# On-chip replication of the scale, zero-point and bias rows, with the row loads moved earlier and shortened

A Trainium2 kernel in raw Bass, reviewed for correctness before it was run.

## The reference

~~~python
import numpy as np
import jax
import jax.numpy as jnp
def _softmax(x, axis=-1):
    return jax.nn.softmax(x, axis=axis)
def _gelu(x):
    return jax.nn.gelu(x, approximate=True)
def _silu(x):
    return jax.nn.silu(x)
def _sigmoid(x):
    return jax.nn.sigmoid(x)
def _layernorm(x, axis=-1, eps=1e-05):
    m = jnp.mean(x, axis=axis, keepdims=True)
    v = jnp.var(x, axis=axis, keepdims=True)
    return (x - m) / jnp.sqrt(v + eps)
def _scatter_add(tgt, idx, src, axis=0):
    return tgt.at[idx].add(src)
def _segment_sum(src, seg, n):
    return jax.ops.segment_sum(src, seg, n)
kernel_name = 'mk_adaln_ffn_d1_seqx_r4_6cd185'
def setup_inputs(seed: int=0):
    np.random.seed(seed)
    _w = jnp.asarray
    def _rec_inputs():
        import jax
        import jax.numpy as jnp
        _rk = jax.random.key(seed)
        x = -7.109e-05 + 0.9999 * jax.random.normal(jax.random.fold_in(_rk, 1), (64, 64, 1024), jnp.float32)
        _lenS = 64 - jax.random.randint(jax.random.fold_in(_rk, 7), (64,), 0, max(1, 64 // 4) + 1, jnp.int32)
        _lenS2 = 64 - jax.random.randint(jax.random.fold_in(_rk, 8), (64,), 0, max(1, 64 // 4) + 1, jnp.int32)
        itok_B_0_15 = jax.random.randint(jax.random.fold_in(_rk, 11), (64,), 0, 16, jnp.int32)
        return (x, itok_B_0_15)
    x, itok_B_0_15 = _rec_inputs()
    def _L0_cond_setup():
        import jax, jax.numpy as jnp
        import numpy as np
        NUM_CONDITIONS = 16
        IN_CH = 64
        OUT_CH = 64
        B = 64
        T = 1024
        key = jax.random.key(seed)
        k_x, k_w, k_c = jax.random.split(key, 3)
        x = jax.random.normal(k_x, (B, IN_CH, T), dtype=jnp.float32)
        bound = float(np.sqrt(6.0 / IN_CH))
        weights = jax.random.uniform(k_w, (NUM_CONDITIONS, IN_CH, OUT_CH), dtype=jnp.float32, minval=-bound, maxval=bound)
        condition = jax.random.randint(k_c, (B,), 0, NUM_CONDITIONS, dtype=jnp.int64)
        return {'x': x, 'weights': weights, 'condition': condition}
    _L0_cond_all = _L0_cond_setup()
    _L0_cond_in = {k: v for k, v in _L0_cond_all.items() if k in ('weights',)}
    del _L0_cond_all
    def _L0_ffn_setup():
        import jax, jax.numpy as jnp
        import numpy as np
        IN_FEATURES = 1024
        def _dequantize(qweight, scale, zero_point):
            N, K_packed = qweight.shape
            groups = K_packed // 3
            p = qweight.reshape(N, groups, 3)
            v0 = p[:, :, 0] & 63
            v1 = p[:, :, 0] >> 6 & 63
            v2 = p[:, :, 1] & 63
            v3 = p[:, :, 2] & 63
            unpacked = jnp.stack([v0, v1, v2, v3], axis=2).reshape(N, groups * 4)
            unpacked = unpacked[:, :IN_FEATURES]
            return (unpacked.astype(jnp.float32) - zero_point) * scale
        key = jax.random.key(seed)
        k1, k2, k3, k4, k5 = jax.random.split(key, 5)
        x = jax.random.normal(k1, (8, 512, 1024), dtype=jnp.float32)
        qweight = jax.random.randint(k2, (1024, 768), 0, 1024, dtype=jnp.int32)
        weight_scale = jax.random.uniform(k3, (1024, 1), dtype=jnp.float32) * 0.02 + 0.001
        weight_zero_point = jax.random.uniform(k4, (1024, 1), dtype=jnp.float32) * 63.0
        bias = jax.random.normal(k5, (1024,), dtype=jnp.float32)
        return {'x': x, 'qweight': qweight, 'weight_scale': weight_scale, 'weight_zero_point': weight_zero_point, 'bias': bias}
    _L0_ffn_all = _L0_ffn_setup()
    _L0_ffn_in = {k: v for k, v in _L0_ffn_all.items() if k in ('qweight', 'weight_scale', 'weight_zero_point', 'bias')}
    del _L0_ffn_all
    return {'x': x, 'itok_B_0_15': itok_B_0_15, 'L0_cond_weights': _L0_cond_in['weights'], 'L0_ffn_qweight': _L0_ffn_in['qweight'], 'L0_ffn_weight_scale': _L0_ffn_in['weight_scale'], 'L0_ffn_weight_zero_point': _L0_ffn_in['weight_zero_point'], 'L0_ffn_bias': _L0_ffn_in['bias']}
def reference(x, itok_B_0_15, L0_cond_weights, L0_ffn_qweight, L0_ffn_weight_scale, L0_ffn_weight_zero_point, L0_ffn_bias):
    import jax
    import jax.numpy as jnp
    def _L0_cond_ref(x, weights, condition):
        import jax, jax.numpy as jnp
        import numpy as np
        NUM_CONDITIONS = 16
        IN_CH = 64
        OUT_CH = 64
        B = 64
        T = 1024
        W = weights[condition]
        return jnp.einsum('bct,bcd->bdt', x, W)
    def _L0_ffn_ref(x, qweight, weight_scale, weight_zero_point, bias):
        import jax, jax.numpy as jnp
        import numpy as np
        IN_FEATURES = 1024
        def _dequantize(qweight, scale, zero_point):
            N, K_packed = qweight.shape
            groups = K_packed // 3
            p = qweight.reshape(N, groups, 3)
            v0 = p[:, :, 0] & 63
            v1 = p[:, :, 0] >> 6 & 63
            v2 = p[:, :, 1] & 63
            v3 = p[:, :, 2] & 63
            unpacked = jnp.stack([v0, v1, v2, v3], axis=2).reshape(N, groups * 4)
            unpacked = unpacked[:, :IN_FEATURES]
            return (unpacked.astype(jnp.float32) - zero_point) * scale
        w = _dequantize(qweight, weight_scale, weight_zero_point)
        return jnp.einsum('bsk,nk->bsn', x, w) + bias
    x = x + _L0_ffn_ref(_L0_cond_ref(x, L0_cond_weights, itok_B_0_15), L0_ffn_qweight, L0_ffn_weight_scale, L0_ffn_weight_zero_point, L0_ffn_bias)
    return x
_drawn_inputs = setup_inputs
def setup_inputs(seed=0):
    import zlib
    import numpy as np
    out = dict(_drawn_inputs(seed))
    spreads = {}
    factors = {}
    for name, (base, spread) in spreads.items():
        noise = np.random.default_rng([zlib.crc32(name.encode()), seed]).standard_normal(out[name].shape)
        drawn = base * np.exp(spread * noise) if base else spread * noise
        out[name] = jnp.asarray(drawn.astype(out[name].dtype))
    for name, factor in factors.items():
        out[name] = (out[name] * factor).astype(out[name].dtype)
    return out
~~~

## The kernel before

This version passed the check below.

~~~python
from contextlib import ExitStack
import concourse.bass as bass
from concourse import mybir
ALU = mybir.AluOpType
ACT = mybir.ActivationFunctionType
F32 = mybir.dt.float32
F32R = mybir.dt.float32r
BF16 = mybir.dt.bfloat16
I32 = mybir.dt.int32
I16 = mybir.dt.int16
P = 128
WARMUP = 9
QCENTER = 32.0
QMASK = 63
QBITS = 6
def adaln_ffn(nc: bass.Bass, x, cond, weights, qweight, scale, zero, bias, out):
    B, C, K = x.shape
    NCOND, _, S = weights.shape
    N, KP = qweight.shape
    assert C == S == P // 2 and N == K
    G = KP // 3
    KT = K // P
    NT = N // P
    H = 2
    NH = N // H
    TILES = B // 2
    RING = 4
    TRIPS = TILES // RING
    assert TILES % RING == 0
    x_rows = x.rearrange("b c k -> (b c) k")
    out_rows = out.rearrange("b s n -> (b s) n")
    with ExitStack() as ctx:
        def sb(name, shape, dt):
            return ctx.enter_context(nc.sbuf_tensor(name, shape, dt))
        def psum(name, shape, dt):
            return ctx.enter_context(nc.psum_tensor(name, shape, dt))
        def sem(name):
            return ctx.enter_context(nc.semaphore(name))
        ids = sb("ids", [1, B], I32)
        x_sb = sb("x_sb", [P, RING, K], F32)
        w_sb = sb("w_sb", [P, RING, S], F32)
        y_hi = sb("y_hi", [P, RING, KT, P], F32R)
        y_lo = sb("y_lo", [P, RING, KT, P], F32R)
        qT = sb("qT", [P, KT, N], F32R)
        q_raw = sb("q_raw", [P, NT, KP], I32)
        q_int = sb("q_int", [P, 4, G, 4], I16)
        ident = sb("ident", [P, P], BF16)
        scale_bc = sb("scale_bc", [P, N], F32)
        bias_bc = sb("bias_bc", [P, N], F32)
        zs_bc = sb("zs_bc", [P, N], F32)
        xsum = sb("xsum", [P, RING], F32)
        ysum = sb("ysum", [P, RING], F32)
        warm = sb("warm", [P, 512], BF16)
        junk = sb("junk", [P, 2, K], BF16)
        resid = sb("resid", [P, RING, N], F32)
        o_sb = sb("o_sb", [P, RING, N], F32)
        y_ps = psum("y_ps", [P, 3, 2, KT, S], F32)
        o_ps = psum("o_ps", [P, H, NH], F32)
        def y_bank(slot, half):
            return y_ps[:, slot, half, :, :].rearrange("p t r -> p (t r)")
        def as_bits(bank):
            return bank.bitcast(BF16).rearrange("p (t n) -> p t n", t=KT)
        o_banks = [o_ps[:, h, :] for h in range(H)]
        free_banks = [y_bank(2, half) for half in range(2)]
        y_banks = [[y_bank(slot, half) for half in range(2)] for slot in range(3)]
        y_banks.append([y_bank(0, 0), o_banks[1]])
        y_banks = [[bank.rearrange("p (t r) -> p t r", t=KT) for bank in pair] for pair in y_banks]
        sum_banks = [o_banks[0], y_bank(0, 1)]
        first_bank = y_bank(1, 0)
        second_quarter = free_banks[1][:, 2 * P:NH]
        qt_banks = [as_bits(free_banks[0]), as_bits(o_banks[1])]
        last_pieces = [(o_ps[:, 1, 0:NH // 2], NH, NH // 2),
                       (y_bank(0, 0)[:, 0:NH // 2], NH + NH // 2, NH // 2)]
        ids_loaded = sem("ids_loaded")
        x_loaded = [sem(f"x_loaded{s}") for s in range(RING)]
        w_loaded = [sem(f"w_loaded{s}") for s in range(RING)]
        q_loaded = [sem(f"q_loaded{n}") for n in range(NT)]
        scale_loaded = sem("scale_loaded")
        zero_loaded = sem("zero_loaded")
        bias_loaded = sem("bias_loaded")
        blank_ready = sem("blank_ready")
        ident_ready = sem("ident_ready")
        left_copied = sem("left_copied")
        left_scaled = sem("left_scaled")
        zs_ready = sem("zs_ready")
        q_part = sem("q_part")
        qt_ps_ready = sem("qt_ps_ready")
        qt_ready = sem("qt_ready")
        warm_ready = sem("warm_ready")
        y_ps_ready = sem("y_ps_ready")
        y_hi_ready = sem("y_hi_ready")
        y_lo_ready = sem("y_lo_ready")
        xsum_ready = sem("xsum_ready")
        ysum_ps_ready = sem("ysum_ps_ready")
        ysum_ready = [sem(f"ysum_ready{half}") for half in range(2)]
        xbias_ready = sem("xbias_ready")
        mixes_begun = sem("mixes_begun")
        sums_begun = sem("sums_begun")
        fourth_begun = sem("fourth_begun")
        resid_ready = sem("resid_ready")
        o_ps_ready = [sem(f"o_ps_ready{h}") for h in range(H)]
        scaled = [sem(f"scaled{h}") for h in range(H)]
        o_ready = [sem(f"o_ready{h}") for h in range(H)]
        o_stored = [[sem(f"o_stored{h}_{s}") for s in range(RING)] for h in range(H)]
        block = ctx.enter_context(nc.Block())
        def x_arrived(eng, j, i):
            eng.wait_ge(x_loaded[j % RING], (i + j // RING + 1) * 16)
        def load_q(eng, n):
            eng.dma_start(q_raw[:, n, :], qweight[n * P:(n + 1) * P, :]).then_inc(q_loaded[n], 16)
        def load_row(eng, dst, src, s):
            eng.dma_start(dst, src.partition_broadcast(P)).then_inc(s, 16)
        def load_w_half(eng, slot, half, entry):
            rows = slice(half * S, (half + 1) * S)
            eng.dma_start(w_sb[rows, slot, :],
                          weights[bass.ds(entry, 1), :, :].rearrange("a c s -> (a c) s")
                          ).then_inc(w_loaded[slot], 16)
        def pick(eng, at):
            return eng.value_load(ids[0:1, bass.ds(at, 1)], min_val=0, max_val=NCOND - 1)
        @block.sync
        def _(sp):
            def load_x(j, i):
                t = i * RING + j
                sp.dma_start(x_sb[:, j % RING, :],
                             x_rows[bass.ds(t * P, P), :]).then_inc(x_loaded[j % RING], 16)
            def load_w(j, i):
                t = i * RING + j
                picked = [pick(sp, t * 2 + half) for half in range(2)]
                for half in range(2):
                    load_w_half(sp, j % RING, half, picked[half])
            def reload(j, i):
                old = i * RING + j - RING + 1
                sp.wait_ge(y_ps_ready, old * 2)
                sp.wait_ge(ysum_ps_ready, old * 2)
                sp.wait_ge(xsum_ready, old)
                sp.wait_ge(xbias_ready, old)
                load_x(j, i)
                load_w(j, i)
            def store(j, i, h):
                t = i * RING + j
                sp.wait_ge(o_ready[h], t + 1)
                sp.dma_start(out_rows[bass.ds(t * P, P), h * NH:(h + 1) * NH],
                             o_sb[:, j, h * NH:(h + 1) * NH]).then_inc(o_stored[h][j], 16)
            def store_last():
                t = TILES - 1
                store(t % RING, t // RING, 0)
                for n, (_, col, width) in enumerate(last_pieces):
                    sp.wait_ge(o_ready[1], t + 1 + n)
                    sp.dma_start(out_rows[t * P:(t + 1) * P, col:col + width],
                                 o_sb[:, t % RING, col:col + width]).then_inc(o_stored[1][t % RING], 16)
            sp.dma_start(ids[:], cond.rearrange("(a b) -> a b", a=1)).then_inc(ids_loaded, 16)
            load_x(0, 0)
            sp.wait_ge(ids_loaded, 16)
            load_w_half(sp, 0, 0, pick(sp, 0))
            load_x(1, 0)
            load_w(1, 0)
            for n in (4, 6):
                load_q(sp, n)
            for j in range(2, RING):
                load_x(j, 0)
                load_w(j, 0)
            load_row(sp, scale_bc[:], scale.rearrange("n a -> (n a)"), scale_loaded)
            load_row(sp, zs_bc[:], zero.rearrange("n a -> (n a)"), zero_loaded)
            load_row(sp, bias_bc[:], bias, bias_loaded)
            for j in range(RING):
                reload(j + RING, 0)
            for j in range(RING):
                if j == RING - 1:
                    sp.wait_ge(y_ps_ready, 4 * RING)
                for h in range(H):
                    store(j, 0, h)
            with sp.Fori(1, TRIPS - 1) as i:
                for j in range(RING):
                    reload(j + RING, i)
                for j in range(RING):
                    for h in range(H):
                        store(j, i, h)
            for j in range(RING - 1):
                for h in range(H):
                    store(j, TRIPS - 1, h)
            store_last()
            for h in range(H):
                for s in range(RING):
                    stores = TRIPS + (len(last_pieces) - 1) * (h == 1 and s == RING - 1)
                    sp.wait_ge(o_stored[h][s], 16 * stores)
        @block.tensor
        def _(pe):
            def wait_mix(j, i):
                t = i * RING + j
                x_arrived(pe, j, i)
                pe.wait_ge(w_loaded[j % RING], (i + j // RING + 1) * 32)
                if not isinstance(t, int) or t >= 2:
                    pe.wait_ge(y_lo_ready, (t - 1) * 2)
            def mix(j, banks):
                slot = j % RING
                Q = P // 2
                for kt in range(KT):
                    for part in range(2):
                        for half in range(2):
                            rows = slice(half * C, (half + 1) * C)
                            k0 = kt * P + part * Q
                            last = nc.tensor.matmul(banks[half][part * Q:(part + 1) * Q, kt, :],
                                                    x_sb[rows, slot, k0:k0 + Q], w_sb[rows, slot, :],
                                                    start=True, stop=True)
                            if kt == KT - 1 and part == 1:
                                last.then_inc(y_ps_ready, 1)
            q_cols = q_int[:, :, :, :].rearrange("p n g j -> p n (g j)").bitcast(BF16)
            def transpose_q(n):
                pe.wait_ge(q_part, 3 * (n + 1))
                if n >= 2:
                    pe.wait_ge(qt_ready, n - 1)
                for kt in range(KT):
                    last = nc.tensor.transpose(qt_banks[n % 2][:, kt, :], q_cols[:, n % 4, kt * P:(kt + 1) * P],
                                               ident[:])
                last.then_inc(qt_ps_ready, 1)
            def wait_linear(j, i, h):
                t = i * RING + j
                if h == 0:
                    pe.wait_ge(y_lo_ready, t * 2 + 2)
                if not isinstance(t, int) or t >= 1:
                    pe.wait_ge(scaled[h], t)
            def linear(j, i, h):
                wait_linear(j, i, h)
                products(o_ps[:, h, :], h * NH, NH, j % RING).then_inc(o_ps_ready[h], 1)
            def products(bank, col, width, slot, kts=range(KT), parts=(y_hi, y_lo)):
                for kt in kts:
                    for part in parts:
                        last = nc.tensor.matmul(bank, part[:, slot, kt, :], qT[:, kt, col:col + width],
                                                start=(kt == 0 and part is y_hi),
                                                stop=(kt == KT - 1 and part is y_lo))
                return last
            def sum_y(j, banks):
                slot = j % RING
                for half in range(2):
                    rows = slice(half * C, (half + 1) * C)
                    place = (half + j) % 2
                    nc.tensor.matmul(banks[half][place * S:(place + 1) * S, slot:slot + 1], w_sb[rows, slot, :],
                                     xsum[rows, slot:slot + 1], start=True, stop=True).then_inc(ysum_ps_ready, 1)
            def mixes(i):
                pe.wait_ge(ysum_ready[1], i)
                pe.sem_inc(mixes_begun, 1)
                for j in range(RING - 1):
                    mix(j, y_banks[j])
                pe.wait_ge(scaled[1], i * RING)
                pe.wait_ge(y_lo_ready, i * RING * 2 + 1)
                pe.sem_inc(fourth_begun, 1)
                mix(3, y_banks[3])
                pe.wait_ge(y_lo_ready, i * RING * 2 + 2)
                pe.sem_inc(sums_begun, 1)
                for j in range(RING):
                    sum_y(j, sum_banks)
            def linears(i):
                pe.wait_ge(y_lo_ready, i * RING * 2 + 3)
                products(first_bank, 0, NH, 0).then_inc(o_ps_ready[0], 1)
                pe.wait_ge(y_lo_ready, (i + 1) * RING * 2)
                linear(0, i, 1)
                pe.wait_ge(ysum_ready[0], i + 1)
                for j in (1, 2):
                    for h in range(H):
                        linear(j, i, h)
            def finish_group(i):
                linear(-1, i, 0)
                pe.wait_ge(scaled[1], i * RING - 1)
                for kt in range(KT):
                    if kt >= KT - RING:
                        slot = kt - (KT - RING)
                        pe.wait_ge(w_loaded[slot], (i + 1) * 32)
                        pe.wait_ge(xsum_ready, i * RING + slot + 1)
                    if kt == KT - 1:
                        pe.wait_ge(scaled[0], i * RING)
                    last = products(o_banks[1], NH, NH, RING - 1, range(kt, kt + 1))
                last.then_inc(o_ps_ready[1], 1)
            def keep_warm(times):
                for _ in range(times):
                    nc.tensor.matmul(free_banks[1], warm[:, 0:P], warm[:], start=True, stop=True)
            def left_half(kts):
                return products(o_ps[:, 0, :], 0, NH, 1, kts)
            def first_quarter(part):
                return products(o_ps[:, 0, 0:2 * P], 0, 2 * P, 0, parts=(part,))
            pe.wait_ge(warm_ready, 1)
            keep_warm(WARMUP)
            pe.wait_ge(ident_ready, 1)
            transpose_q(0)
            keep_warm(2)
            wait_mix(0, 0)
            mix(0, y_banks[0])
            transpose_q(1)
            transpose_q(2)
            pe.wait_ge(qt_ready, 2)
            pe.wait_ge(y_hi_ready, 2)
            first_quarter(y_hi)
            pe.wait_ge(y_lo_ready, 2)
            first_quarter(y_lo).then_inc(o_ps_ready[0], 1)
            transpose_q(3)
            wait_mix(1, 0)
            mix(1, y_banks[1])
            pe.wait_ge(qt_ready, 4)
            products(second_quarter, 2 * P, NH - 2 * P, 0).then_inc(o_ps_ready[0], 1)
            transpose_q(4)
            transpose_q(5)
            pe.wait_ge(left_copied, 1)
            pe.wait_ge(y_lo_ready, 4)
            left_half(range(0, KT // 2))
            transpose_q(6)
            left_half(range(KT // 2, KT)).then_inc(o_ps_ready[0], 1)
            transpose_q(7)
            for j in (2, 3):
                wait_mix(j, 0)
                mix(j, y_banks[j - 2])
            pe.wait_ge(qt_ready, 7)
            pe.wait_ge(scaled[0], 1)
            pe.wait_ge(xsum_ready, RING)
            for j in range(RING):
                sum_y(j, free_banks)
            pe.wait_ge(qt_ready, NT)
            linear(0, 0, 1)
            for half in range(2):
                pe.wait_ge(ysum_ready[half], 1)
            products(free_banks[0], NH, NH, 1).then_inc(o_ps_ready[1], 1)
            linear(2, 0, 0)
            pe.wait_ge(scaled[1], 1)
            products(o_banks[1], NH, NH, 2).then_inc(o_ps_ready[1], 1)
            with pe.Fori(1, TRIPS) as i:
                finish_group(i)
                mixes(i)
                linears(i)
            linear(-1, TRIPS, 0)
            pe.wait_ge(scaled[1], TILES - 1)
            for bank, col, width in last_pieces:
                products(bank, col, width, RING - 1).then_inc(o_ps_ready[1], 1)
        @block.scalar
        def _(act):
            def sum_x(j, i):
                x_arrived(act, j, i)
                if not isinstance(i, int) or i * RING + j >= RING:
                    act.wait_ge(ysum_ps_ready, (i * RING + j - RING + 1) * 2)
                if not isinstance(i, int) or i * RING + j >= 2:
                    act.wait_ge(xsum_ready, i * RING + j - 1)
                nc.scalar.activation(junk[:, j % 2, :], x_sb[:, j % RING, :], ACT.Copy,
                                     accum_out=xsum[:, j % RING:j % RING + 1]).then_inc(xsum_ready, 1)
            def high(j, i, banks, halves=range(2)):
                t = i * RING + j
                for half in halves:
                    act.wait_ge(y_ps_ready, t * 2 + half + 1)
                    cols = slice(half * S, (half + 1) * S)
                    nc.scalar.activation(y_hi[:, j % RING, :, cols], banks[half],
                                         ACT.Copy).then_inc(y_hi_ready, 1)
            def copy_sums(half, banks, i):
                rows = slice(half * C, (half + 1) * C)
                act.wait_ge(ysum_ps_ready, (i + 1) * 2 * RING)
                for odd in range(2):
                    place = (half + odd) % 2
                    last = nc.scalar.activation(ysum[rows, odd:RING:2],
                                                banks[half][place * S:(place + 1) * S, odd:RING:2],
                                                ACT.Copy, scale=-1.0)
                last.then_inc(ysum_ready[half], 1)
            def place_q(n):
                act.wait_ge(qt_ps_ready, n + 1)
                nc.scalar.activation(qT[:, :, n * P:(n + 1) * P], qt_banks[n % 2].bitcast(I16), ACT.Copy,
                                     bias=-QCENTER).then_inc(qt_ready, 1)
            for n in range(2):
                load_q(act, n)
            act.wait_ge(warm_ready, 1)
            nc.scalar.activation(junk[:, 1, 0:1], warm[:, 0:1], ACT.Copy)
            act.wait_ge(ids_loaded, 16)
            load_w_half(act, 0, 1, pick(act, 1))
            for n in (2, 3, 5, 7):
                load_q(act, n)
            place_q(0)
            high(0, 0, y_banks[0], range(1))
            place_q(1)
            place_q(2)
            sum_x(0, 0)
            place_q(3)
            high(1, 0, y_banks[1])
            sum_x(1, 0)
            place_q(4)
            place_q(5)
            sum_x(2, 0)
            place_q(6)
            sum_x(3, 0)
            place_q(7)
            high(2, 0, y_banks[0])
            for half in range(2):
                copy_sums(half, free_banks, 0)
            high(3, 0, y_banks[1])
            for j in range(RING):
                sum_x(j + RING, 0)
            def step(i, sums=True):
                for j in range(RING - 1):
                    high(j, i, y_banks[j])
                act.wait_ge(resid_ready, i * RING)
                for half in range(2):
                    copy_sums(half, sum_banks, i)
                high(RING - 1, i, y_banks[RING - 1])
                if sums:
                    for j in range(RING):
                        sum_x(j + RING, i)
            with act.Fori(1, TRIPS - 1) as i:
                step(i)
            step(TRIPS - 1, sums=False)
        @block.vector
        def _(dve):
            def unpack_q(n):
                dve.wait_ge(q_loaded[n], 16)
                words = q_raw[:, n, :].bitcast(I16).rearrange("p (g w e) -> p g w e", w=3, e=2)
                to = q_int[:, n % 4, :, :]
                if n >= 4:
                    dve.wait_ge(qt_ps_ready, n - 3)
                nc.vector.tensor_scalar(to[:, :, 0], words[:, :, 0, 0], QMASK, None,
                                        ALU.bitwise_and).then_inc(q_part, 1)
                nc.vector.tensor_scalar(to[:, :, 1], words[:, :, 0, 0], QBITS, QMASK,
                                        ALU.logical_shift_right, ALU.bitwise_and).then_inc(q_part, 1)
                nc.vector.tensor_scalar(to[:, :, 2:4], words[:, :, 1:3, 0], QMASK, None,
                                        ALU.bitwise_and).then_inc(q_part, 1)
            def low(j, i, banks):
                t = i * RING + j
                for half in range(2):
                    dve.wait_ge(y_hi_ready, t * 2 + half + 1)
                    cols = slice(half * S, (half + 1) * S)
                    nc.vector.tensor_tensor(y_lo[:, j % RING, :, cols], banks[half],
                                            y_hi[:, j % RING, :, cols].bitcast(F32),
                                            ALU.subtract).then_inc(y_lo_ready, 1)
            def residual(j, i):
                t = i * RING + j
                dve.wait_ge(xbias_ready, t + 1)
                for half in range(2):
                    dve.wait_ge(ysum_ready[half], i + 1)
                nc.vector.scalar_tensor_tensor(resid[:, j % RING, :], zs_bc[:], ysum[:, j % RING:j % RING + 1],
                                               resid[:, j % RING, :], ALU.mult, ALU.add).then_inc(resid_ready, 1)
            def scale_out(j, i, h, bank=None):
                t = i * RING + j
                cols = slice(h * NH, (h + 1) * NH)
                dve.wait_ge(o_ps_ready[h], t + 1 + (h == 0))
                if not isinstance(i, int) or i:
                    dve.wait_ge(o_stored[h][j], i * 16)
                    if j == 0 and h == 0:
                        bank = first_bank
                nc.vector.tensor_tensor(o_sb[:, j, cols], o_banks[h] if bank is None else bank, scale_bc[:, cols],
                                        ALU.mult).then_inc(scaled[h], 1)
            def add_residual(j, i, h):
                t = i * RING + j
                cols = slice(h * NH, (h + 1) * NH)
                dve.wait_ge(scaled[h], t + 1)
                dve.wait_ge(resid_ready, t + 1)
                nc.vector.tensor_tensor(o_sb[:, j, cols], o_sb[:, j, cols],
                                        resid[:, j % RING, cols], ALU.add).then_inc(o_ready[h], 1)
            def finish(j, i, h):
                scale_out(j, i, h)
                add_residual(j, i, h)
            nc.vector.memset(warm[:], 0.0).then_inc(warm_ready, 1)
            for n in range(3):
                unpack_q(n)
            dve.wait_ge(y_ps_ready, 2)
            dve.wait_ge(y_hi_ready, 1)
            nc.vector.tensor_copy(y_hi[:, 0, :, S:2 * S], y_banks[0][1]).then_inc(y_hi_ready, 1)
            low(0, 0, y_banks[0])
            unpack_q(3)
            dve.wait_ge(o_ps_ready[0], 1)
            nc.vector.tensor_copy(o_sb[:, 0, 0:2 * P], o_ps[:, 0, 0:2 * P]).then_inc(left_copied, 1)
            unpack_q(4)
            unpack_q(5)
            low(1, 0, y_banks[1])
            dve.wait_ge(o_ps_ready[0], 2)
            nc.vector.tensor_copy(o_sb[:, 0, 2 * P:NH], second_quarter).then_inc(scaled[0], 1)
            unpack_q(6)
            unpack_q(7)
            dve.wait_ge(scale_loaded, 16)
            dve.wait_ge(left_copied, 1)
            dve.wait_ge(scaled[0], 1)
            nc.vector.tensor_tensor(o_sb[:, 0, 0:NH], o_sb[:, 0, 0:NH], scale_bc[:, 0:NH],
                                    ALU.mult).then_inc(left_scaled, 1)
            dve.wait_ge(zero_loaded, 16)
            nc.vector.scalar_tensor_tensor(zs_bc[:], zs_bc[:], QCENTER, scale_bc[:],
                                           ALU.subtract, ALU.mult).then_inc(zs_ready, 1)
            scale_out(1, 0, 0)
            low(2, 0, y_banks[0])
            low(3, 0, y_banks[1])
            scale_out(0, 0, 1)
            dve.wait_ge(zs_ready, 1)
            residual(0, 0)
            scale_out(1, 0, 1, free_banks[0])
            residual(1, 0)
            residual(2, 0)
            scale_out(2, 0, 0)
            residual(3, 0)
            dve.wait_ge(left_scaled, 1)
            for h in range(H):
                add_residual(0, 0, h)
            scale_out(2, 0, 1)
            for j in (1, 2):
                for h in range(H):
                    add_residual(j, 0, h)
            for h in range(H):
                finish(3, 0, h)
            with dve.Fori(1, TRIPS - 1) as i:
                for j in range(RING):
                    low(j, i, y_banks[j])
                for j in range(RING):
                    residual(j, i)
                    for h in range(H):
                        finish(j, i, h)
            for j in range(RING):
                low(j, TRIPS - 1, y_banks[j])
            for j in range(RING - 1):
                residual(j, TRIPS - 1)
                for h in range(H):
                    finish(j, TRIPS - 1, h)
            residual(RING - 1, TRIPS - 1)
            finish(RING - 1, TRIPS - 1, 0)
            t = TILES - 1
            dve.wait_ge(o_stored[1][t % RING], (TRIPS - 1) * 16)
            for n, (bank, col, width) in enumerate(last_pieces):
                cols = slice(col, col + width)
                dve.wait_ge(o_ps_ready[1], t + 1 + n)
                nc.vector.tensor_tensor(o_sb[:, t % RING, cols], bank, scale_bc[:, cols], ALU.mult).then_inc(scaled[1], 1)
                dve.wait_ge(scaled[1], t + 1 + n)
                nc.vector.tensor_tensor(o_sb[:, t % RING, cols], o_sb[:, t % RING, cols], resid[:, t % RING, cols],
                                        ALU.add).then_inc(o_ready[1], 1)
        @block.gpsimd
        def _(pool):
            nc.gpsimd.memset(ident[:], 0.0).then_inc(blank_ready, 1)
            pool.wait_ge(blank_ready, 1)
            nc.gpsimd.affine_select(out=ident[:], in_=ident[:], compare_op=ALU.not_equal, fill=1.0, base=0,
                                    pattern=[[-1, P]], channel_multiplier=1).then_inc(ident_ready, 1)
            pool.wait_ge(bias_loaded, 16)
            pool.wait_ge(q_part, 3 * NT)
            def add_bias(j, i):
                x_arrived(pool, j, i)
                if not isinstance(i, int) or i * RING + j >= RING:
                    for h in range(H):
                        pool.wait_ge(o_ready[h], i * RING + j - RING + 1)
                nc.gpsimd.tensor_tensor(resid[:, j % RING, :], x_sb[:, j % RING, :], bias_bc[:],
                                        ALU.add).then_inc(xbias_ready, 1)
            for j in range(RING):
                add_bias(j, 0)
            pool.wait_ge(o_ready[1], RING)
            with pool.Fori(1, TRIPS) as i:
                for j in range(RING):
                    add_bias(j, i)
_INS = ['x', 'itok_B_0_15', 'L0_cond_weights', 'L0_ffn_qweight', 'L0_ffn_weight_scale',
        'L0_ffn_weight_zero_point', 'L0_ffn_bias']
def kernel(**inputs):
    import numpy as _np
    import concourse.bacc as _bacc
    from concourse import mybir as _mybir
    from concourse.bass_utils import run_bass_kernel_spmd as _run
    nc = _bacc.Bacc("TRN2", target_bir_lowering=False, num_devices=1)
    arrays, args = {}, []
    for name in _INS:
        a = _np.ascontiguousarray(inputs[name])
        arrays[f"in_{name}_dram"] = a
        args.append(nc.dram_tensor(f"in_{name}_dram", a.shape, _mybir.dt.from_np(a.dtype), kind="ExternalInput").ap())
    args.append(nc.dram_tensor("out_0_dram", inputs["x"].shape, _mybir.dt.float32, kind="ExternalOutput").ap())
    adaln_ffn(nc, *args)
    r = _run(nc, [arrays], core_ids=[0])
    return r.results[0]["out_0_dram"]
~~~

## The change

The scale, zero-point and bias rows were each broadcast by DMA to all 128 partitions, which costs 512 KiB of DMA traffic per row. This version loads each row only into the first partition of each 32-partition quadrant. VectorE then replicates it inside the quadrant with an in-place `stream_shuffle` whose mask is all zeros. Because the loads are now small, they are issued before the third and fourth x tiles, and every consumer waits for the shuffle instead of the DMA.

~~~diff
--- before.py
+++ after.py
@@ -12,8 +12,9 @@
 WARMUP = 9
 QCENTER = 32.0
 QMASK = 63
 QBITS = 6
+QUADRANT = 32
 def adaln_ffn(nc: bass.Bass, x, cond, weights, qweight, scale, zero, bias, out):
     B, C, K = x.shape
     NCOND, _, S = weights.shape
     N, KP = qweight.shape
@@ -77,8 +78,11 @@
         q_loaded = [sem(f"q_loaded{n}") for n in range(NT)]
         scale_loaded = sem("scale_loaded")
         zero_loaded = sem("zero_loaded")
         bias_loaded = sem("bias_loaded")
+        scale_spread = sem("scale_spread")
+        zero_spread = sem("zero_spread")
+        bias_spread = sem("bias_spread")
         blank_ready = sem("blank_ready")
         ident_ready = sem("ident_ready")
         left_copied = sem("left_copied")
         left_scaled = sem("left_scaled")
@@ -107,9 +111,9 @@
             eng.wait_ge(x_loaded[j % RING], (i + j // RING + 1) * 16)
         def load_q(eng, n):
             eng.dma_start(q_raw[:, n, :], qweight[n * P:(n + 1) * P, :]).then_inc(q_loaded[n], 16)
         def load_row(eng, dst, src, s):
-            eng.dma_start(dst, src.partition_broadcast(P)).then_inc(s, 16)
+            eng.dma_start(dst[0:P:QUADRANT, :], src.partition_broadcast(P // QUADRANT)).then_inc(s, 16)
         def load_w_half(eng, slot, half, entry):
             rows = slice(half * S, (half + 1) * S)
             eng.dma_start(w_sb[rows, slot, :],
                           weights[bass.ds(entry, 1), :, :].rearrange("a c s -> (a c) s")
@@ -154,14 +158,14 @@
             load_x(1, 0)
             load_w(1, 0)
             for n in (4, 6):
                 load_q(sp, n)
+            load_row(sp, scale_bc, scale.rearrange("n a -> (n a)"), scale_loaded)
+            load_row(sp, zs_bc, zero.rearrange("n a -> (n a)"), zero_loaded)
+            load_row(sp, bias_bc, bias, bias_loaded)
             for j in range(2, RING):
                 load_x(j, 0)
                 load_w(j, 0)
-            load_row(sp, scale_bc[:], scale.rearrange("n a -> (n a)"), scale_loaded)
-            load_row(sp, zs_bc[:], zero.rearrange("n a -> (n a)"), zero_loaded)
-            load_row(sp, bias_bc[:], bias, bias_loaded)
             for j in range(RING):
                 reload(j + RING, 0)
             for j in range(RING):
                 if j == RING - 1:
@@ -411,8 +415,11 @@
                 nc.vector.tensor_scalar(to[:, :, 1], words[:, :, 0, 0], QBITS, QMASK,
                                         ALU.logical_shift_right, ALU.bitwise_and).then_inc(q_part, 1)
                 nc.vector.tensor_scalar(to[:, :, 2:4], words[:, :, 1:3, 0], QMASK, None,
                                         ALU.bitwise_and).then_inc(q_part, 1)
+            def spread(row, loaded, s):
+                dve.wait_ge(loaded, 16)
+                nc.vector.stream_shuffle(row[:], row[:], mask=[0] * QUADRANT).then_inc(s, 1)
             def low(j, i, banks):
                 t = i * RING + j
                 for half in range(2):
                     dve.wait_ge(y_hi_ready, t * 2 + half + 1)
@@ -463,17 +470,20 @@
             dve.wait_ge(o_ps_ready[0], 2)
             nc.vector.tensor_copy(o_sb[:, 0, 2 * P:NH], second_quarter).then_inc(scaled[0], 1)
             unpack_q(6)
             unpack_q(7)
-            dve.wait_ge(scale_loaded, 16)
+            spread(scale_bc, scale_loaded, scale_spread)
+            spread(zs_bc, zero_loaded, zero_spread)
+            dve.wait_ge(scale_spread, 1)
             dve.wait_ge(left_copied, 1)
             dve.wait_ge(scaled[0], 1)
             nc.vector.tensor_tensor(o_sb[:, 0, 0:NH], o_sb[:, 0, 0:NH], scale_bc[:, 0:NH],
                                     ALU.mult).then_inc(left_scaled, 1)
-            dve.wait_ge(zero_loaded, 16)
+            dve.wait_ge(zero_spread, 1)
             nc.vector.scalar_tensor_tensor(zs_bc[:], zs_bc[:], QCENTER, scale_bc[:],
                                            ALU.subtract, ALU.mult).then_inc(zs_ready, 1)
             scale_out(1, 0, 0)
+            spread(bias_bc, bias_loaded, bias_spread)
             low(2, 0, y_banks[0])
             low(3, 0, y_banks[1])
             scale_out(0, 0, 1)
             dve.wait_ge(zs_ready, 1)
@@ -521,9 +531,9 @@
             nc.gpsimd.memset(ident[:], 0.0).then_inc(blank_ready, 1)
             pool.wait_ge(blank_ready, 1)
             nc.gpsimd.affine_select(out=ident[:], in_=ident[:], compare_op=ALU.not_equal, fill=1.0, base=0,
                                     pattern=[[-1, P]], channel_multiplier=1).then_inc(ident_ready, 1)
-            pool.wait_ge(bias_loaded, 16)
+            pool.wait_ge(bias_spread, 1)
             pool.wait_ge(q_part, 3 * NT)
             def add_bias(j, i):
                 x_arrived(pool, j, i)
                 if not isinstance(i, int) or i * RING + j >= RING:
~~~

## The check

The check is the build for the chip, then a run in the instruction-level simulator with its race detector on. The run must end, and the outputs must be finite and agree with the reference within bounds. The ways it can end:

A. it passes
B. a data race: two accesses to the same memory (SBUF, PSUM or DRAM) that nothing orders, a PSUM bank conflict among them
C. a semaphore race: a wait that different increments can meet, or an increment or clear that is not ordered with a wait and can change what the wait sees
D. deadlock or hang: instructions wait on each other for ever, whether the build finds the cycle, the simulator stops, or the run times out
E. NaN or inf turns up in an output or on the way
F. wrong values: finite, but they differ from the reference by more than the check allows
G. a read of memory that was never written or still holds another tile's data, or an access out of bounds
H. the build refuses the kernel: no space, an operand or instruction that the hardware rules do not allow, or a check of the builder such as low-precision accumulation
I. the chip stops the program with an error

## The review, before the run

**Partly written source (least trusted).** `load_row` now writes `dst[0:P:QUADRANT, :]`, which is partitions 0, 32, 64 and 96. `spread` then runs `stream_shuffle(row[:], row[:], mask=[0] * QUADRANT)` over all 128 partitions.
- The input operand therefore names 124 partitions that nothing has written, and the simulator holds NaN there.
- A mask of 32 zeros makes every output lane copy lane 0 of its own quadrant, and lane 0 is loaded in all four quadrants. The 128 output rows are finite and exact fp32 copies.
- The NaN lanes are selected by no output. A fault follows only if the simulator judges the whole input operand rather than the values the instruction produces. No line in the kernel closes this.

**In-place shuffle.** Source and destination are the same addresses with the same pattern. The Trainium skill's page "VectorE: DVE Perf Modes" gives STREAM_SHUFFLE only a 1x program, fp32 included. The two-port split that breaks partially overlapping copies cannot occur, and each column is read before it is overwritten. The skill's GPSIMD page says that `STREAM_SHUFFLE` can broadcast. The mask stays inside each quadrant, so no routing between quadrants is needed.

**DMA shape.** The destination steps 32 partitions in dim 0, and the source is `partition_broadcast(4)`, so both sides are 4 x 1024. The skill's DMA page says that a DMA takes its partition from dim 0 alone, and that is the dim stepped here. The compute-engine rule of a one-row partition step does not bind this DMA, and the shuffle uses full `row[:]`. Four divides both outer dims, so k is 4. The completion count still reaches 16, which matches `wait_ge(loaded, 16)`.

**scale_bc.**
- Order is DMA, `scale_loaded` 16, shuffle, then `scale_spread` 1.
- The first reader is the `left_scaled` multiply, which follows `dve.wait_ge(scale_spread, 1)`.
- Every later `scale_out` and the zs computation are on VectorE after that wait. Safe.

**zs_bc.**
- `zero_spread` is waited on before `scalar_tensor_tensor(zs_bc[:], zs_bc[:], QCENTER, ...)`.
- `residual` still follows `zs_ready`. Safe.

**bias_bc.**
- The only reader is GpSimd's `add_bias`. It now waits `bias_spread` 1 rather than `bias_loaded`.
- The buffer is never rewritten, so one wait covers every loop trip. Safe.

**Deadlock.** GpSimd now depends on VectorE reaching `spread(bias_bc, ...)`, which sits after `scale_out(1, 0, 0)`.
- That `scale_out` waits `o_ps_ready[0] >= 3`: the two quarters of tile 0, then `left_half` of tile 1.
- `left_half` needs `transpose_q(6)`, `left_copied` and `y_lo_ready` 4. None needs GpSimd beyond `ident_ready`, which comes before its new wait.
- The first VectorE wait on `xbias_ready` is in `residual(0, 0)`, after the bias spread.
- SP's `reload` waits on `xbias_ready` come after all row loads and all four first-group x and w loads. No cycle.

**Reordered loads.** The three rows are issued before `load_x(2, 0)`. The only earlier SP wait is `ids_loaded`. The x, w and q semaphores keep their increments and targets.

**Buffers touched by the later GpSimd start.** `resid` slots get their first write in `add_bias(j, 0)`. The reload of slot j waits `xbias_ready >= j + 1`, so a later `add_bias` delays the reload and does not race it.

**Semaphores.** There were 55 and there are now 58. Each new one has one increment of 1, and no other increment can meet its wait.

**PSUM, loops and numerics.** No bank, matmul or loop body changed. The copied rows carry the same fp32 values as the old DMA broadcast.

**Build.** The shuffle operands are fp32, 128 partitions, start partition 0, with a 32-entry mask. The stepped partition slice as a DMA destination is new to this kernel and carries a small risk of refusal.

A 0.66, B 0.03, C 0.01, D 0.03, E 0.08, F 0.03, G 0.09, H 0.06, I 0.01.

Forecast: A

## The result

The version read memory that it had not written, or went out of bounds.

~~~text
RuntimeError: Attempt to read data for sbuf tensor scale_bc (id: 15) accessed memory that's partially uninitialized
~~~

## The repair

A later version passed the same check. Against the failing version:

~~~diff
--- before.py
+++ after.py
@@ -79,6 +79,7 @@
         scale_loaded = sem("scale_loaded")
         zero_loaded = sem("zero_loaded")
         bias_loaded = sem("bias_loaded")
+        rows_blank = sem("rows_blank")
         scale_spread = sem("scale_spread")
         zero_spread = sem("zero_spread")
         bias_spread = sem("bias_spread")
@@ -159,6 +160,7 @@
             load_w(1, 0)
             for n in (4, 6):
                 load_q(sp, n)
+            sp.wait_ge(rows_blank, 3)
             load_row(sp, scale_bc, scale.rearrange("n a -> (n a)"), scale_loaded)
             load_row(sp, zs_bc, zero.rearrange("n a -> (n a)"), zero_loaded)
             load_row(sp, bias_bc, bias, bias_loaded)
@@ -532,6 +534,8 @@
             pool.wait_ge(blank_ready, 1)
             nc.gpsimd.affine_select(out=ident[:], in_=ident[:], compare_op=ALU.not_equal, fill=1.0, base=0,
                                     pattern=[[-1, P]], channel_multiplier=1).then_inc(ident_ready, 1)
+            for row in (scale_bc, zs_bc, bias_bc):
+                nc.gpsimd.memset(row[:], 0.0).then_inc(rows_blank, 1)
             pool.wait_ge(bias_spread, 1)
             pool.wait_ge(q_part, 3 * NT)
             def add_bias(j, i):
~~~

## Which parts matter

Each of these was run through the same check:

- only the part of the repair at lines 82 to 82 (from `scale_spread = sem("scale_spread")`) of the failing version: read memory that it had not written, or went out of bounds, as before
- the repair without its part at lines 162 to 162 (from `load_row(sp, scale_bc, scale.rearrange("n a -> (n a)"), scale_loaded)`) of the failing version: failed with a data race ("RaceCondition: Single-core race (core 0) / WRITE(scale_bc) without proper synchronization with prior op WRITE(scale_bc) which is Pool instruction #8, but this WRITE is only synchronized with Pool instructions through #4. The current op is SDMA packets on HWDGE queue of SP (qSPDynamicHW) engines 0,1,2,3 (#8 on engine 0). / Prior Instruction I-1935 :  PL Memset out=[dt.float32@scale_bc_set:[[1024, 128], [1, 1024]]] mode=Const constant=0  update:S[rows_blank]++1")
- the repair without its part at lines 535 to 535 (from `pool.wait_ge(bias_spread, 1)`) of the failing version: deadlocked ("DeadlockException: Deadlock detected! / simulate(): machine quiescent with 7 timeline(s) still parked — deadlock: /   core 0 I-101: parked on SemWait { wait: SyncWait { sync_type: semaphore, id: 120, ant_name: Some("rows_blank"), wait_mode: sem_ge_imm, wait_value: Some(3), wait_reg: None }, receive_overhead_ns: 0 }")

## Why

**The fault.** The load and the shuffle cover different partitions of the same buffer. `load_row` writes `dst[0:P:QUADRANT, :]`, which with `P = 128` and `QUADRANT = 32` is partitions 0, 32, 64 and 96. `spread` then issues `nc.vector.stream_shuffle(row[:], row[:], mask=[0] * QUADRANT)`, and its input operand is all 128 partitions.

Nothing else writes the rows first. In the version before, the DMA broadcast filled all 128 partitions. After the change, 124 of 128 are unwritten when VectorE reaches the first call, `spread(scale_bc, scale_loaded, scale_spread)`.

This is not an ordering fault. `dve.wait_ge(loaded, 16)` holds the shuffle until the DMA has landed, but the DMA never covers the other 124 partitions. The tool's words match: `scale_bc` is "partially uninitialized". The mask sends only lane 0 of each quadrant to the outputs, but the simulator judged the memory the operand names, not the lanes that reach an output.

**The repair.** It has three parts:
- GpSimd fills each row with `nc.gpsimd.memset(row[:], 0.0).then_inc(rows_blank, 1)`. This makes all 128 partitions written, and it is the part that supplies the missing bytes.
- SP runs `sp.wait_ge(rows_blank, 3)` before the three `load_row` calls. The memset and the DMA both write partitions 0, 32, 64 and 96, so the DMA must come second or a memset could erase a loaded row.
- `rows_blank = sem("rows_blank")` declares the semaphore.

The runs of parts bear this out. The declaration alone leaves the failure as it was. Without the SP wait, the detector reports the DMA's WRITE of `scale_bc` against the Pool memset's WRITE of it. Without the memsets, SP stops at its wait for 3 on `rows_blank`. That wait comes before the row loads in SP's order, and no instruction is left to raise the semaphore. In this form all three parts are needed, and no line is idle.

The memsets also have to sit before `pool.wait_ge(bias_spread, 1)`. `bias_spread` needs the bias DMA, which now needs `rows_blank`. Placed after that wait, the memsets would close a cycle (not run).

**Cure or silence.** The zeros give defined contents to lanes that the shuffle reads and discards. The repaired version agreed with the reference. Had the zeros been selected, most rows of `scale_bc` would have been zero and the outputs wrong. So the repair satisfies the read check without changing any value that is used.

**Not settled.** The run stopped at `scale_bc`. `zs_bc` and `bias_bc` follow the same pattern and by reading would be refused too, but no run shows it. The run without the memsets deadlocked, so it does not test the unwritten read again. Whether a smaller blanking would pass is not run.

## On a chip

Probably no harm to the result: the all-zero mask discards the unwritten lanes, so stale bytes there would not reach a replicated row. This rests on the mask in the code and on the repaired version agreeing with the reference in the simulator. Nothing shown ran on a chip.

## The review in hindsight

The review named the exact place and cause, put it first as least trusted, and still chose A with 0.09 on G.

What went wrong is the weight given to a suspicion that the review stated rightly: "A fault follows only if the simulator judges the whole input operand rather than the values the instruction produces. No line in the kernel closes this." That left the suspicion open, yet the forecast put 0.66 on A and 0.09 on G. Its supporting argument, "The NaN lanes are selected by no output", answers whether NaN could reach an output, which is only part of case E. It does not answer whether an operand may cover unwritten bytes, which is case G.

The code and the words of case G, "a read of memory that was never written", pointed to the answer to that second question. `dst[0:P:QUADRANT, :]` writes 4 partitions and `row[:]` names 128. No memset or other write to `scale_bc` stands between, and the old load had written all 128. The kernel shown as passing has no instruction that reads such a partly written operand, so nothing supported the assumption that discarded lanes are exempt.

The review's ordering and deadlock findings are not contradicted by the later passing version, which keeps the same shuffles, spread waits and early loads.

## What to carry to other kernels

When a change narrows what a load writes, compare the written partitions with the full operand of every later instruction that reads the buffer, including lanes the instruction throws away. The simulator here refused a shuffle over a partly written tensor although its mask selected only written lanes. If a blanking write that also covers the loaded partitions is added to fix this, it must be ordered before the load, because both write those partitions: without that wait, the run failed with a data race.
